# Software pipeline of the prefix-sum stage reworked: new stage order, double-buffered `ex`, in-place scan with a `carry` column

A Trainium2 kernel in raw Bass, reviewed for correctness before it was run.

## The reference

~~~python
import numpy as np
import jax
import jax.numpy as jnp
def _softmax(x, axis=-1):
    return jax.nn.softmax(x, axis=axis)
def _gelu(x):
    return jax.nn.gelu(x, approximate=True)
def _silu(x):
    return jax.nn.silu(x)
def _sigmoid(x):
    return jax.nn.sigmoid(x)
def _layernorm(x, axis=-1, eps=1e-05):
    m = jnp.mean(x, axis=axis, keepdims=True)
    v = jnp.var(x, axis=axis, keepdims=True)
    return (x - m) / jnp.sqrt(v + eps)
def _scatter_add(tgt, idx, src, axis=0):
    return tgt.at[idx].add(src)
def _segment_sum(src, seg, n):
    return jax.ops.segment_sum(src, seg, n)
kernel_name = 'mk_prb_d1_jaxref_r4_50d9b7'
def setup_inputs(seed: int=0):
    np.random.seed(seed)
    _w = jnp.asarray
    def _L0_attn_setup():
        import jax, jax.numpy as jnp
        import numpy as np
        B, T, D = (8, 1024, 256)
        key = jax.random.key(seed)
        ks = jax.random.split(key, 7)
        s1 = 1.0 / np.sqrt(D)
        return {'x': jax.random.normal(ks[0], (B, T, D), dtype=jnp.float32), 'W1': jax.random.normal(ks[1], (D, D), dtype=jnp.float32) * s1, 'b1': jnp.zeros((D,), dtype=jnp.float32), 'w2': jax.random.normal(ks[2], (1, D), dtype=jnp.float32) * s1, 'b2': jnp.zeros((1,), dtype=jnp.float32), 'Wc': jax.random.normal(ks[3], (D, 2 * D), dtype=jnp.float32) * (1.0 / np.sqrt(2 * D)), 'bc': jnp.zeros((D,), dtype=jnp.float32)}
    _L0_attn_in = _L0_attn_setup()
    def _L0_ffn_setup():
        import jax, jax.numpy as jnp
        import numpy as np
        DIM = 256
        HIDDEN = 768
        SCALE = 1.0 / 127.0
        def _dequant(w_int, dtype):
            return w_int.astype(dtype) * jnp.asarray(SCALE, dtype)
        key = jax.random.key(seed)
        k_x, k_g, k_u, k_d = jax.random.split(key, 4)
        x = jax.random.normal(k_x, (4, 512, DIM), dtype=jnp.float32)
        w_gate = jax.random.randint(k_g, (HIDDEN, DIM), -127, 128, dtype=jnp.int32)
        w_up = jax.random.randint(k_u, (HIDDEN, DIM), -127, 128, dtype=jnp.int32)
        w_down = jax.random.randint(k_d, (DIM, HIDDEN), -127, 128, dtype=jnp.int32)
        return {'x': x, 'w_gate': w_gate, 'w_up': w_up, 'w_down': w_down}
    _L0_ffn_in = _L0_ffn_setup()
    _d = {'L0_attn_x': _L0_attn_in['x'], 'L0_attn_W1': _L0_attn_in['W1'], 'L0_attn_b1': _L0_attn_in['b1'], 'L0_attn_w2': _L0_attn_in['w2'], 'L0_attn_b2': _L0_attn_in['b2'], 'L0_attn_Wc': _L0_attn_in['Wc'], 'L0_attn_bc': _L0_attn_in['bc'], 'L0_ffn_w_gate': _L0_ffn_in['w_gate'], 'L0_ffn_w_up': _L0_ffn_in['w_up'], 'L0_ffn_w_down': _L0_ffn_in['w_down']}
    _x0 = _d['L0_attn_x']
    _d['L0_attn_x'] = jax.random.normal(jax.random.fold_in(jax.random.key(seed), 1), (2, 4096, 256), dtype=_x0.dtype)
    del _x0
    return _d
def reference(L0_attn_x, L0_attn_W1, L0_attn_b1, L0_attn_w2, L0_attn_b2, L0_attn_Wc, L0_attn_bc, L0_ffn_w_gate, L0_ffn_w_up, L0_ffn_w_down):
    def _L0_attn_ref(x, W1, b1, w2, b2, Wc, bc):
        import jax, jax.numpy as jnp
        import numpy as np
        B, T, D = (8, 1024, 256)
        h = jnp.tanh(jnp.einsum('btd,ed->bte', x, W1) + b1)
        s = (jnp.einsum('btd,od->bto', h, w2) + b2)[..., 0]
        m = jnp.max(s, axis=1, keepdims=True)
        e = jnp.exp(s - m)
        num = jnp.cumsum(e[..., None] * x, axis=1)
        den = jnp.cumsum(e, axis=1)[..., None]
        ctx = num / den
        combined = jnp.concatenate((ctx, x), axis=2)
        out = jnp.tanh(jnp.einsum('btk,dk->btd', combined, Wc) + bc)
        return out
    def _L0_ffn_ref(x, w_gate, w_up, w_down):
        import jax, jax.numpy as jnp
        import numpy as np
        DIM = 256
        HIDDEN = 768
        SCALE = 1.0 / 127.0
        def _dequant(w_int, dtype):
            return w_int.astype(dtype) * jnp.asarray(SCALE, dtype)
        wg = _dequant(w_gate, x.dtype)
        wu = _dequant(w_up, x.dtype)
        wd = _dequant(w_down, x.dtype)
        gate = jnp.einsum('bsd,hd->bsh', x, wg)
        up = jnp.einsum('bsd,hd->bsh', x, wu)
        h = jax.nn.silu(gate) * up
        return jnp.einsum('bsh,dh->bsd', h, wd)
    x = L0_attn_x
    xn = _layernorm(x, axis=-1)
    x = x + _L0_attn_ref(xn, L0_attn_W1, L0_attn_b1, L0_attn_w2, L0_attn_b2, L0_attn_Wc, L0_attn_bc) + _L0_ffn_ref(xn, L0_ffn_w_gate, L0_ffn_w_up, L0_ffn_w_down)
    return x
_drawn_inputs = setup_inputs
def setup_inputs(seed=0):
    import zlib
    import numpy as np
    out = dict(_drawn_inputs(seed))
    spreads = {'L0_attn_b1': (0.0, 0.1), 'L0_attn_bc': (0.0, 0.1)}
    factors = {}
    for name, (base, spread) in spreads.items():
        noise = np.random.default_rng([zlib.crc32(name.encode()), seed]).standard_normal(out[name].shape)
        drawn = base * np.exp(spread * noise) if base else spread * noise
        out[name] = jnp.asarray(drawn.astype(out[name].dtype))
    for name, factor in factors.items():
        out[name] = (out[name] * factor).astype(out[name].dtype)
    return out
~~~

## The kernel before

This version passed the check below.

Parts that the change does not touch are left out, as marked.

~~~python
from contextlib import ExitStack
import numpy as np
import concourse.bass as bass
from concourse import mybir
F32 = mybir.dt.float32
F16 = mybir.dt.float16
BF16 = mybir.dt.bfloat16
I32 = mybir.dt.int32
ALU = mybir.AluOpType
ACT = mybir.ActivationFunctionType
AX = mybir.AxisListType
P = 128
SEQS, SEQ_LEN, D, HID = 2, 4096, 256, 768
TOKENS = SEQS * SEQ_LEN
BLK = 512
PAIR = 2 * P
NBLK = TOKENS // BLK
BLK_SEQ = SEQ_LEN // BLK
TILES = TOKENS // P
TILES_SEQ = SEQ_LEN // P
KD = D // P
KH = HID // P
EPS = 1e-5
INV127 = float(np.float32(1.0 / 127.0))
INT_LIMIT = 127.0
FLOAT_LIMIT = 8.0
X_UP = 1024.0
W_UP = 4096.0
H_UP = 0.5
BANKS = 8
TH_RING = 3
STAT_GROUPS = [[0], [1], [2], [3, 4], [5, 6], [7, 8], [9, 10], [11, 12], [13, 14, 15]]
def plan_order():
    def spread(into, what):
        mixed, n = [], 0
        for m, st in enumerate(into):
            mixed.append(st)
            while n < len(what) and (n + 1) * len(into) <= (m + 1) * len(what):
                mixed.append(what[n])
                n += 1
        return mixed + what[n:]
    def stats(g):
        return [("B", i) for i in STAT_GROUPS[g]] + [("T", g)] if g < len(STAT_GROUPS) else []
    def turn(i):
        return [st for pr in range(2) for st in [("Lb", i, pr)] + ([("La", i + 1, pr)] if i + 1 < NBLK else [])]
    def products(i):
        return [("S", i, 0), ("S", i, 1)]
    def scores(i):
        return [("St", i, 0), ("St", i, 1), ("Sv", i, 0), ("Sv", i, 1)]
    def pool(i):
        c = [[("C", i - 1, 0)], [("C", i - 1, 1)]] if i else [[], []]
        end = [[("Ct", i - 1, 0)], [("Ct", i - 1, 1)]] if i else [[], []]
        return ([("N0", i), ("N", i, 0), ("N", i, 1)] + c[0] + [("Nd", i, 0)] + c[1] + [("Nd", i, 1)]
                + end[0] + [("Nl", i, 0)] + end[1] + [("Nl", i, 1)])
    fill = {k: [] for k in range(NBLK)}
    for k in range(8):
        a, b = 2 * k + 1, 2 * k + 2
        fill[k] += spread(turn(a), stats(k + 3)) + products(a)
        if b < NBLK:
            fill[k] += spread(turn(b), scores(a)) + products(b)
        fill[k + 1] += scores(min(b, NBLK - 1))
    for n in range(3):
        fill[5 + n] = fill[5 + n][:4] + pool(n) + fill[5 + n][4:]
    rest_pools = [st for n in range(3, NBLK) for st in pool(n)]
    for k in range(8, NBLK):
        fill[k] += rest_pools[len(rest_pools) * (k - 8) // 8:len(rest_pools) * (k - 7) // 8]
    softmax = {}
    for seq, tiles in enumerate(((24, 26, 27, 29), (50, 52, 54, 56))):
        for m, tile in enumerate(tiles):
            softmax[tile] = (f"M{m}", seq)
    order = []
    for k in range(NBLK):
        rest = fill[k] + ([("C", k, 0), ("C", k, 1), ("Ct", k, 0), ("Ct", k, 1)] if k == NBLK - 1 else [])
        first = FIRST_FILL if k == 0 else 0
        for j in range(KH):
            order.append(("G", k, j))
            if j == 0 and k:
                order.append(("Gf", k - 1))
            if j == 1 and k:
                order += [("D", k - 1, 0), ("D", k - 1, 1)]
            if KH * k + j in softmax:
                order.append(softmax[KH * k + j])
            done = max(0, j - first)
            if j >= first:
                order += rest[len(rest) * done // (KH - first):len(rest) * (done + 1) // (KH - first)]
    last = NBLK - 1
    return order[:-4] + [("Gf", last)] + order[-4:] + [("D", last, 0), ("D", last, 1)]
FIRST_FILL = 2
ORDER = [("Lb", 0, 0), ("Lb", 0, 1), ("B", 1), ("T", 1), ("S", 0, 0), ("S", 0, 1), ("St", 0, 0), ("St", 0, 1),
         ("Sv", 0, 0), ("Sv", 0, 1), ("W", 0), ("B", 2), ("T", 2), ("La", 1, 0), ("La", 1, 1)] + plan_order()
def plan_banks():
    groups = []
    for st in ORDER:
        kind, i = st[0], st[1]
        if kind in ("Lb", "S", "D", "C", "M1", "M2", "M3"):
            groups.append(st)
        elif kind == "G":
            groups += [("Gg",) + st[1:], ("Gu",) + st[1:]]
        elif kind == "N0":
            groups += [("Ne", i), ("Nr", i)]
    return groups
GROUPS = plan_banks()
GROUP_NO = {g: n for n, g in enumerate(GROUPS)}
TANHS = [st for st in ORDER if st[0] in ("S", "C")]
TANH_NO = {g: n for n, g in enumerate(TANHS)}
def block_kernel(nc, x, w1, wc, wg, wu, wd, biases, w2b2_in, ident_in, tri_in, fold_in, out):
    with ExitStack() as ctx:
        def sb(name, shape, dt):
            return ctx.enter_context(nc.sbuf_tensor(name, shape, dt))
        def sem(name):
            return ctx.enter_context(nc.semaphore(name))
        bank = [ctx.enter_context(nc.psum_tensor(f"bank{n}", [P, BLK], F32)) for n in range(BANKS)]
        xres = sb("xres", [P, TILES, D], F32)
        xt = sb("xt", [P, KD * TOKENS], F32)
        xt32 = xt[:, :].rearrange("p (k t) -> p k t", k=KD)
        xt16 = xt[:, :].bitcast(F16).rearrange("p (s k t) -> p s k t", s=2, k=KD)
        WD_SHARE = KH * D * 2 // 3
        n_int, n_w1, n_wc = KH * D, KD * D, 2 * KD * D
        wide = sb("wide", [P, 3 * n_int + n_w1 + n_wc], F32)
        wg32, wu32, wd32 = (wide[:, n * n_int:(n + 1) * n_int] for n in range(3))
        w1_32 = wide[:, 3 * n_int:3 * n_int + n_w1].rearrange("p (k n) -> p k n", k=KD)
        wc_32 = wide[:, 3 * n_int + n_w1:].rearrange("p (k n) -> p k n", k=2 * KD)
        narrow = sb("narrow", [P, 3 * n_int + 2 * (n_w1 + n_wc)], F16)
        wg16, wu16, wd16 = (narrow[:, n * n_int:(n + 1) * n_int] for n in range(3))
        w1_16 = narrow[:, 3 * n_int:3 * n_int + 2 * n_w1].rearrange("p (s k n) -> p s k n", s=2, k=KD)
        wc_16 = narrow[:, 3 * n_int + 2 * n_w1:].rearrange("p (s k n) -> p s k n", s=2, k=2 * KD)
        H_RING = 8
        h16 = wide[:, 0:H_RING * BLK].bitcast(F16).rearrange("p (s r t) -> p s r t", s=2, r=H_RING)
        h32 = wide[:, H_RING * BLK:(H_RING + 2) * BLK].rearrange("p (r t) -> p r t", r=2)
        H_RING_WIDE = 7
        hw = narrow[:, 0:H_RING_WIDE * 2 * BLK].bitcast(F32).rearrange("p (r t) -> p r t", r=H_RING_WIDE)
        xnat = sb("xnat", [P, 2, 2, D], F32)
        sg = sb("sg", [P, 2, BLK], F32)
        th = sb("th", [P, TH_RING, BLK], F32)
        erow = sb("erow", [P, BLK], F32)
        rrow = sb("rrow", [P, BLK], F32)
        ex = sb("ex", [P, KD, BLK], F32)
        num = sb("num", [P, KD, BLK], F32)
        cparts = sb("cparts", [P, KD * BLK], F32)
        c32 = cparts[:, :].rearrange("p (k t) -> p k t", k=KD)
        c16 = cparts[:, :].bitcast(F16).rearrange("p (s k t) -> p s k t", s=2, k=KD)
        ident = sb("ident", [P, P], F32)
        ident_b = sb("ident_b", [P, P], BF16)
        tri = sb("tri", [P, P], F32)
        ones = sb("ones", [P, P], F32)
        fold = sb("fold", [3 * TILES_SEQ, TILES_SEQ], BF16)
        w2b2 = sb("w2b2", [P, D + 1], F32)
        w2b, b2b = w2b2[:, 0:D], w2b2[:, D:D + 1]
        bias = sb("bias", [P, 2 * D], F32)
        stats = sb("stats", [P, 4, 6], F32)
        mv = sb("mv", [P, TILES, 2], F32)
        rstd = sb("rstd", [P, TILES], F32)
        newton = sb("newton", [P, TILES], F32)
        veps = sb("veps", [P, TILES], F32)
        seed = sb("seed", [P, TILES], I32)
        one = sb("one", [P, 1], F32)
        limit = sb("limit", [P, 1], F32)
        spare = sb("spare", [P, SEQS], F32)
        score = sb("score", [P, TILES], F32)
        ee = sb("ee", [P, TILES], F32)
        sm = sb("sm", [P, 8, TILES_SEQ + 1], F32)
        mxb = sb("mxb", [P, P], F32)
# ... lines 163 to 165 left out
        flag = sb("flag", [1, 1], I32)
        s_x = [sem(f"s_x{i}") for i in range(NBLK)]
        s_w1, s_wc, s_wg, s_wu, s_wd, s_cst = map(sem, ("s_w1", "s_wc", "s_wg", "s_wu", "s_wd", "s_cst"))
        s_bias = sem("s_bias")
        s_out = sem("s_out")
        v_set, v_ok, v_flag, v_bn, v_mv, v_rs, v_rs0, v_xn, v_xlo, v_sb, v_s, v_h, v_hlo, v_d, v_num, v_ctx, \
            v_yb, v_m, v_w = map(sem, ("v_set", "v_ok", "v_flag", "v_bn", "v_mv", "v_rs", "v_rs0", "v_xn",
                                       "v_xlo", "v_sb", "v_s", "v_h", "v_hlo", "v_d", "v_num", "v_ctx", "v_yb",
                                       "v_m", "v_w"))
        a_ok, a_x, a_s, a_sg, a_h, a_er, a_c, a_y, a_e, a_w = map(
            sem, ("a_ok", "a_x", "a_s", "a_sg", "a_h", "a_er", "a_c", "a_y", "a_e", "a_w"))
        p_ok, p_x, p_s, p_g, p_u, p_d, p_y, p_er, p_m = map(
            sem, ("p_ok", "p_x", "p_s", "p_g", "p_u", "p_d", "p_y", "p_er", "p_m"))
        g_set, g_rs, g_x, g_ex, g_clo, g_y, g_w = map(sem, ("g_set", "g_rs", "g_x", "g_ex", "g_clo", "g_y", "g_w"))
        N_CONST = 4
        M_STEPS = 14
        M_MAX, M_NEG, M_DEN, M_PARTS, M_T = 3, 4, 7, 13, 14
        NEWTON, SEED_STEPS = 3, 3
        ROOT_STEPS = 1 + 4 * NEWTON
        MAGIC = float(0x5F3759DF)
        A_W, V_W, G_W = 3, 1, 2
        def half(t):
            return t.rearrange("p (a n) -> p a n", a=2)
        def tokens(i, pr):
            return slice(i * BLK + pr * PAIR, i * BLK + (pr + 1) * PAIR)
        block = ctx.enter_context(nc.Block())
        class Program:
            def __init__(self, wide_operands):
                self.wide = wide_operands
                if wide_operands:
# ... lines 196 to 199 left out
                    self.weights_ready = {"G": [(a_w, A_W + 1), (v_w, V_W + 1)], "D": [(g_w, G_W + 1)]}
                else:
                    self.passes, self.passes_int = [(0, 0), (1, 0), (0, 1)], [(0, 0), (1, 0)]
                    self.x_up, self.w_up = X_UP, W_UP
# ... lines 204 to 210 left out
            def xn(self, s, k, t):
                return xt32[:, k, t] if self.wide else xt16[:, s, k, t]
            def ctx(self, s, k, t):
                return c32[:, k, t] if self.wide else c16[:, s, k, t]
            def w1(self, s, k):
                return w1_32[:, k, :] if self.wide else w1_16[:, s, k, :]
            def wc(self, s, k):
                return wc_32[:, k, :] if self.wide else wc_16[:, s, k, :]
            def up(self, which, k, j):
                w = (wg32, wu32) if self.wide else (wg16, wu16)
                return w[which][:, k * HID + j * P:k * HID + (j + 1) * P]
            def down(self, k):
                return (wd32 if self.wide else wd16)[:, k * D:(k + 1) * D]
            def h(self, s, n, t):
                return hw[:, n % self.h_ring, t] if self.wide else h16[:, s, n % self.h_ring, t]
            def x_ready(self, i, pr):
                return (a_x if self.wide else v_xlo), 2 * i + pr + 1
            def h_ready(self, n):
                return (v_h if self.wide else v_hlo), n + 1
            def ctx_ready(self, i, k):
                return (a_c if self.wide else g_clo), KD * i + k + 1
            def freed(self, g):
                kind, i = g[0], g[1]
# ... lines 234 to 263 left out
        def _(sp):
# ... lines 265 to 281 left out
            for i in range(NBLK):
                for pr in range(2):
                    sp.wait_ge(g_y if i < NBLK - 1 else v_d, 2 * i + pr + 1)
                    sp.dma_start(token_rows(out, i, pr),
                                 xres[:, 4 * i + 2 * pr:4 * i + 2 * pr + 2, :]).then_inc(s_out, 16)
            sp.wait_ge(s_out, 16 * 2 * NBLK)
        def turn(pe, i, pr):
            b = bank_of(("Lb", i, pr))
            pe.wait_ge(v_xn, 2 * i + pr + 1)
# ... lines 291 to 295 left out
        def tensor_program(pe, pg):
# ... lines 297 to 301 left out
            def stage(st):
# ... lines 303 to 330 left out
                elif kind == "D":
# ... lines 332 to 334 left out
                    for t in range(2):
                        tok = slice(pr * PAIR + t * P, pr * PAIR + (t + 1) * P)
                        todo = [(k, s) for k in range(KH) for s in pg.passes_int]
                        for n, (k, (sh, sw)) in enumerate(todo):
                            mm = pe.matmul(b[:, t * D:(t + 1) * D], pg.h(sh, KH * i + k, tok), pg.down(k),
                                           start=n == 0, stop=n == len(todo) - 1)
                    mm.then_inc(p_d, 1)
                elif kind == "N0":
                    seq, t0 = i // BLK_SEQ, (i % BLK_SEQ) * (BLK // P)
                    if i % BLK_SEQ == 0:
                        pe.wait_ge(v_m, M_STEPS * seq + M_T)
                    for q, name in enumerate(("Ne", "Nr")):
                        b = open_bank((name, i))
                        for t in range(BLK // P):
                            mm = pe.matmul(b[:, t * P:(t + 1) * P],
                                           fold[:, t0 + t:t0 + t + 1].to_broadcast([3 * TILES_SEQ, P]),
                                           erT[:, seq, q, :], start=True, stop=True)
                        mm.then_inc(p_er, 1)
                elif kind == "C":
                    pr = st[2]
                    b = open_bank(st)
                    pe.wait_ge(*pg.ctx_ready(i, KD - 1))
                    for t in range(2):
                        blk = slice(pr * PAIR + t * P, pr * PAIR + (t + 1) * P)
                        tok = slice(i * BLK + blk.start, i * BLK + blk.stop)
                        dst = b[:, t * D:(t + 1) * D]
                        todo = [(k, s) for k in range(2 * KD) for s in pg.passes]
                        for n, (k, (sx, sw)) in enumerate(todo):
                            lhs = pg.ctx(sx, k, blk) if k < KD else pg.xn(sx, k - KD, tok)
                            mm = pe.matmul(dst, lhs, pg.wc(sw, k), start=n == 0, stop=n == len(todo) - 1)
                    mm.then_inc(p_y, 1)
                elif kind == "M1":
# ... lines 367 to 369 left out
                elif kind == "M2":
# ... lines 371 to 373 left out
                    pe.matmul(b[:, 0:TILES_SEQ], tri[:, :], e, start=True, stop=True)
                    pe.matmul(b[:, TILES_SEQ:2 * TILES_SEQ], ones[:, :], e,
                              start=True, stop=True).then_inc(p_m, 1)
                elif kind == "M3":
# ... lines 378 to 385 left out
            for st in ORDER:
                if st[0] not in seen:
                    seen.add(st[0])
                    for s, count in pg.weights_ready.get(st[0], ()):
                        pe.wait_ge(s, count)
                stage(st)
        def scalar_program(act, pg):
            def h_hi(i, j):
# ... lines 394 to 399 left out
                act.wait_ge(v_h, n + 1)
                act.activation(pg.h(0, n, slice(0, BLK)), h32[:, n % 2, :], ACT.Copy).then_inc(a_h, 1)
            def stage(st):
                kind, i = st[0], st[1]
                if kind == "W" and pg.wide:
                    act.activation(wg32, wg32.bitcast(I32), ACT.Copy, scale=INV127).then_inc(a_w, 1)
                elif kind == "Lb":
                    pr = st[2]
                    act.wait_ge(p_x, 2 * i + pr + 1)
                    dst = xt32[:, :, tokens(i, pr)] if pg.wide else xt16[:, 0, :, tokens(i, pr)]
                    act.activation(dst, half(bank_of(st)[:, :]), ACT.Copy, scale=pg.x_up).then_inc(a_x, 1)
                elif kind in ("St", "Ct"):
                    pr, t = st[2], th[:, TANH_NO[(kind[0],) + st[1:]] % TH_RING, :]
                    act.wait_ge(v_sb if kind == "St" else v_yb, 2 * i + pr + 1)
                    act.activation(t, t, ACT.Tanh).then_inc(a_s if kind == "St" else a_y, 1)
                elif kind == "G":
                    j = st[2]
                    n = KH * i + j
                    if n >= 2:
                        act.wait_ge(v_h, n - 1)
                    act.wait_ge(p_g, n + 1)
                    act.activation(sg[:, n % 2, :], bank_of(("Gg", i, j))[:, :], ACT.Silu,
                                   scale=pg.silu_scale).then_inc(a_sg, 1)
                    if j and not pg.wide:
                        h_hi(i, j - 1)
                elif kind == "Gf" and not pg.wide:
                    h_hi(i, KH - 1)
                elif kind == "N0":
                    if i:
                        act.wait_ge(g_ex, KD * i)
                    act.wait_ge(p_er, 2 * i + 1)
                    act.activation(erow[:, :], bank_of(("Ne", i))[:, :], ACT.Copy).then_inc(a_er, 1)
                    if i:
                        act.wait_ge(v_ctx, KD * i)
                    act.wait_ge(p_er, 2 * i + 2)
                    act.activation(rrow[:, :], bank_of(("Nr", i))[:, :], ACT.Copy).then_inc(a_er, 1)
                elif kind == "Nl":
                    k = st[2]
                    if i:
                        act.wait_ge(p_y, 2 * i)
                    act.wait_ge(v_ctx, KD * i + k + 1)
                    act.activation(pg.ctx(0, k, slice(0, BLK)), ex[:, k, :], ACT.Copy).then_inc(a_c, 1)
                elif kind == "M1":
                    act.wait_ge(v_m, M_STEPS * i + M_NEG)
                    act.activation(ee[:, i * TILES_SEQ:(i + 1) * TILES_SEQ], sm[:, 0, 0:TILES_SEQ],
                                   ACT.Exp, bias=sm[:, 7, 1:2]).then_inc(a_e, 1)
                    act.activation(spare[:, i:i + 1], one[:, :], ACT.Silu)
            for st in ORDER:
                stage(st)
        def vector_stats(dve, i):
            dve.wait_ge(s_x[i], 16)
            if i:
                dve.wait_ge(v_mv, i)
            for t in range(4):
                ins = dve.bn_stats(stats[:, t, :], xres[:, 4 * i + t, :])
            ins.then_inc(v_bn, 1)
            dve.wait_ge(v_bn, i + 1)
            for t in range(4):
                ins = dve.bn_aggr(mv[:, 4 * i + t, :], stats[:, t, :])
            ins.then_inc(v_mv, 1)
        def columns(g):
            return slice(4 * STAT_GROUPS[g][0], 4 * STAT_GROUPS[g][-1] + 4)
        def root_seed(dve, g):
            t, n = columns(g), [SEED_STEPS * g]
            def step(ins):
                n[0] += 1
# ... lines 466 to 469 left out
            step(dve.tensor_scalar(seed[:, t], veps[:, t].bitcast(I32), 1, None, ALU.logical_shift_right))
            step(dve.tensor_scalar(rstd[:, t].bitcast(I32), seed[:, t], -1.0, MAGIC, ALU.mult, ALU.add))
        def root_newton(eng, s, g, done):
            t, n = columns(g), [done]
# ... lines 474 to 477 left out
            eng.wait_ge(v_rs, SEED_STEPS * (g + 1))
            step(eng.tensor_scalar(veps[:, t], veps[:, t], -0.5, 0.0, ALU.mult, ALU.add))
            for _ in range(NEWTON):
                step(eng.tensor_tensor(newton[:, t], rstd[:, t], rstd[:, t], ALU.mult))
                step(eng.tensor_tensor(newton[:, t], newton[:, t], veps[:, t], ALU.mult))
                step(eng.tensor_scalar(newton[:, t], newton[:, t], 1.0, 1.5, ALU.mult, ALU.add))
                step(eng.tensor_tensor(rstd[:, t], rstd[:, t], newton[:, t], ALU.mult))
        def root_ready(i):
            g = next(g for g, blocks in enumerate(STAT_GROUPS) if i in blocks)
            return (v_rs0, ROOT_STEPS) if g == 0 else (g_rs, ROOT_STEPS * g)
        def vector_normalise(dve, i, pr):
            n = 2 * i + pr
# ... lines 490 to 493 left out
            for t in range(2):
                c = 4 * i + 2 * pr + t
                ins = dve.tensor_scalar(xnat[:, pr, t, :], xres[:, c, :], mv[:, c, 0:1], rstd[:, c:c + 1],
                                        ALU.subtract, ALU.mult)
            ins.then_inc(v_xn, 1)
        def vector_program(dve, pg):
            def h_lo(i, j):
                n = KH * i + j
                dve.wait_ge(a_h, n + 1)
                dve.tensor_tensor(pg.h(1, n, slice(0, BLK)), h32[:, n % 2, :], pg.h(0, n, slice(0, BLK)),
                                  ALU.subtract).then_inc(v_hlo, 1)
            def softmax_start(b):
# ... lines 506 to 513 left out
                step(dve.tensor_reduce(sm[:, 7, 0:1], sm[:, 0, 0:TILES_SEQ], AX.X, ALU.max), 2)
                step(dve.tensor_copy(mxb[:, :], sm[:, 7, 0:1].to_broadcast([P, P])), 3)
            def softmax_max(b):
                dve.wait_ge(p_m, 3 * b + 1)
                dve.tensor_reduce(sm[:, 7, 1:2], bank_of(("M1", b))[:, 0:P], AX.X, ALU.max,
                                  negate=True).then_inc(v_m, 1)
            def softmax_sums(b):
# ... lines 521 to 526 left out
                before, den, r1, r2 = (sm[:, q, :] for q in range(1, 5))
                ts = slice(0, TILES_SEQ)
                dve.wait_ge(p_m, 3 * b + 2)
                dve.memset(before[:, 0:1], 0.0).then_inc(v_m, 1)
                n[0] += 1
                step(dve.tensor_tensor_scan(before[:, 1:TILES_SEQ + 1],
                                            ones[:, 0:TILES_SEQ], m[:, TILES_SEQ:2 * TILES_SEQ],
                                            0.0, ALU.mult, ALU.add))
                step(dve.tensor_tensor(den[:, ts], m[:, ts], before[:, ts], ALU.add))
                step(dve.reciprocal(den[:, ts], den[:, ts]))
# ... lines 537 to 552 left out
            def stage(st):
                kind, i = st[0], st[1]
                if kind == "W" and pg.wide:
                    dve.wait_ge(g_w, 1)
                    dve.tensor_scalar(wu32, wu32.bitcast(I32), INV127, None, ALU.mult).then_inc(v_w, 1)
                elif kind == "W":
                    dve.wait_ge(a_w, 3)
                    dve.scalar_tensor_tensor(out=wc_16[:, 1, :, :], in0=wc_32, scalar=W_UP,
                                             in1=wc_16[:, 0, :, :], op0=ALU.mult,
                                             op1=ALU.subtract).then_inc(v_w, 1)
                elif kind == "B":
# ... lines 564 to 566 left out
                elif kind == "La":
                    vector_normalise(dve, i, st[2])
                elif kind == "Lb" and not pg.wide:
                    pr = st[2]
                    dve.wait_ge(a_x, 2 * i + pr + 1)
                    dve.scalar_tensor_tensor(out=xt16[:, 1, :, tokens(i, pr)], in0=half(bank_of(st)[:, :]),
                                             scalar=X_UP, in1=xt16[:, 0, :, tokens(i, pr)],
                                             op0=ALU.mult, op1=ALU.subtract).then_inc(v_xlo, 1)
                elif kind in ("S", "C"):
                    which, pr, n = "SC".index(kind), st[2], TANH_NO[st]
# ... lines 577 to 582 left out
                    dve.scalar_tensor_tensor(out=half(th[:, n % TH_RING, :]), in0=half(bank_of(st)[:, :]),
                                             scalar=pg.tanh_scale, in1=row.to_broadcast([P, 2, D]),
                                             op0=ALU.mult, op1=ALU.add).then_inc((v_sb, v_yb)[which], 1)
                elif kind == "Sv":
                    pr, n = st[2], TANH_NO[("S",) + st[1:]]
                    dve.wait_ge(a_s, 2 * i + pr + 1)
                    for t in range(2):
                        c = 4 * i + 2 * pr + t
                        h = th[:, n % TH_RING, t * D:(t + 1) * D]
                        ins = dve.tensor_tensor_reduce(h, h, w2b, 1.0, 0.0, ALU.mult, ALU.add,
                                                       score[:, c:c + 1])
                    ins.then_inc(v_s, 1)
                elif kind == "G":
                    j = st[2]
                    n = KH * i + j
                    if pg.wide:
# ... lines 599 to 601 left out
                        if n >= H_RING_WIDE:
                            dve.wait_ge(p_d, 2 * ((n - H_RING_WIDE) // KH + 1))
                        dst = pg.h(0, n, slice(0, BLK))
                    else:
                        if n == 0:
                            dve.wait_ge(a_w, A_W)
                            dve.wait_ge(g_w, G_W)
                            dve.wait_ge(v_w, V_W)
                        if n >= 2:
                            dve.wait_ge(v_hlo, n - 1)
                        dst = h32[:, n % 2, :]
                    dve.wait_ge(a_sg, n + 1)
                    dve.wait_ge(p_u, n + 1)
                    dve.scalar_tensor_tensor(out=dst, in0=bank_of(("Gu", i, j))[:, :], scalar=pg.up_scale,
                                             in1=sg[:, n % 2, :], op0=ALU.mult, op1=ALU.mult).then_inc(v_h, 1)
                    if j and not pg.wide:
                        h_lo(i, j - 1)
                elif kind == "Gf" and not pg.wide:
                    h_lo(i, KH - 1)
                elif kind == "D":
                    pr = st[2]
                    dve.wait_ge(p_d, 2 * i + pr + 1)
                    if i == NBLK - 1:
                        dve.wait_ge(g_y, 2 * i + pr + 1)
                    t = xres[:, 4 * i + 2 * pr:4 * i + 2 * pr + 2, :].rearrange("p t d -> p (t d)")
                    dve.scalar_tensor_tensor(out=t, in0=bank_of(st)[:, :], scalar=pg.down_scale, in1=t,
                                             op0=ALU.mult, op1=ALU.add).then_inc(v_d, 1)
                elif kind == "Nd":
                    k = st[2]
                    n = KD * i + k + 1
                    dve.wait_ge(g_ex, n)
                    if i:
                        dve.wait_ge(v_ctx, n - KD)
                    first = i % BLK_SEQ == 0
                    dve.tensor_tensor_scan(num[:, k, :], ones[:, 0:1].to_broadcast([P, BLK]), ex[:, k, :],
                                           0.0 if first else num[:, k, BLK - 1:BLK],
                                           ALU.mult, ALU.add).then_inc(v_num, 1)
                    dve.wait_ge(v_num, n)
                    dve.wait_ge(a_er, 2 * i + 2)
                    dve.tensor_tensor(ex[:, k, :], num[:, k, :], rrow[:, :], ALU.mult).then_inc(v_ctx, 1)
                elif kind == "M0":
                    softmax_start(i)
                elif kind == "M1":
                    softmax_max(i)
                elif kind == "M2":
                    softmax_sums(i)
                elif kind == "M3":
                    softmax_rows(i)
            for st in ORDER:
                stage(st)
        def pool_program(pool, pg):
            if pg.wide:
                pool.tensor_scalar(wd32, wd32.bitcast(I32), INV127, 0.0, ALU.mult, ALU.add).then_inc(g_w, 1)
            for st in ORDER:
                if st[0] == "T":
                    root_newton(pool, g_rs, st[1], ROOT_STEPS * (st[1] - 1))
                elif st[0] == "Nl" and not pg.wide:
                    _, i, k = st
                    pool.wait_ge(a_c, KD * i + k + 1)
                    pool.tensor_tensor(c16[:, 1, k, :], ex[:, k, :], c16[:, 0, k, :],
                                       ALU.subtract).then_inc(g_clo, 1)
                elif st[0] == "Ct":
                    _, i, pr = st
                    pool.wait_ge(a_y, 2 * i + pr + 1)
                    if i < NBLK - 1:
                        pool.wait_ge(v_d, 2 * i + pr + 1)
                    t = xres[:, 4 * i + 2 * pr:4 * i + 2 * pr + 2, :].rearrange("p t d -> p (t d)")
                    pool.tensor_tensor(t, t, th[:, TANH_NO[("C", i, pr)] % TH_RING, :], ALU.add).then_inc(g_y, 1)
                if st[0] != "N":
                    continue
                _, i, k = st
                n = KD * i + k + 1
                tok = slice(i * BLK, (i + 1) * BLK)
                pool.wait_ge(*pg.x_ready(i, 1))
                if i:
                    pool.wait_ge(*pg.ctx_ready(i - 1, k))
                if pg.wide:
                    src = xt32[:, k, tok]
                else:
                    pool.tensor_tensor(ex[:, k, :], xt16[:, 0, k, tok], xt16[:, 1, k, tok],
                                       ALU.add).then_inc(g_x, 1)
                    pool.wait_ge(g_x, n)
                    src = ex[:, k, :]
                pool.wait_ge(a_er, 2 * i + 1)
                pool.tensor_tensor(ex[:, k, :], src, erow[:, :], ALU.mult).then_inc(g_ex, 1)
        def branch(eng, program, who):
            eng.wait_ge(v_flag, 1)
            narrow_ok = who.value_load(flag[0:1, 0:1], min_val=0, max_val=1)
            with who.If(narrow_ok == 1):
                program(eng, Program(False))
            with who.Else():
                program(eng, Program(True))
        def check_reduce(dve, n, w, axis):
            return dve.tensor_reduce(guard[:, n:n + 1], w, axis, ALU.max, apply_absolute_value=True)
        @block.scalar
        def _(act):
            def excess(w, n):
                beyond = num[:, :, :].rearrange("p k t -> p (k t)").bitcast(BF16)[:, 0:w.shape[1]]
                for side, sign in enumerate((1.0, -1.0)):
                    if n + side > 2:
                        act.wait_ge(a_ok, n + side - 2)
                    act.activation(beyond, w.bitcast(I32), ACT.Relu, bias=limit[:, 0:1], scale=sign,
                                   accum_out=guard[:, n + side:n + side + 1]).then_inc(a_ok, 1)
            act.wait_ge(v_set, 1)
            act.activation(spare[:, 0:1], one[:, :], ACT.Silu)
            act.wait_ge(s_wg, 16)
            excess(wg32, 2)
            act.wait_ge(s_w1, 16)
            act.activation(w1_16[:, 0, :, :], w1_32, ACT.Copy, scale=W_UP).then_inc(a_w, 1)
            act.activation(wg16, wg32.bitcast(I32), ACT.Copy).then_inc(a_w, 1)
            act.wait_ge(s_wc, 16)
            act.activation(wc_16[:, 0, :, :], wc_32, ACT.Copy, scale=W_UP).then_inc(a_w, 1)
            act.wait_ge(s_wd, 16)
            excess(wd32[:, WD_SHARE:], 4)
            branch(act, scalar_program, nc.scalar)
        @block.tensor
        def _(pe):
            pe.wait_ge(g_set, 1)
            turn(pe, 0, 0)
            turn(pe, 0, 1)
            pe.wait_ge(v_ok, 1)
            pe.matmul(bank[BANKS - 1][:, 0:1], ones[:, :], guard[:, 8:9], start=True, stop=True).then_inc(p_ok, 1)
            branch(pe, tensor_program, nc.tensor)
        @block.gpsimd
        def _(pool):
            pool.wait_ge(s_cst, 16 * N_CONST)
            pool.tensor_copy(ident_b[:, :], ident[:, :]).then_inc(g_set, 1)
            for weight, copy, loaded in ((wu32, wu16, s_wu), (wd32, wd16, s_wd)):
                pool.wait_ge(loaded, 16)
                pool.tensor_scalar(copy, weight.bitcast(I32), 1.0, 0.0, ALU.mult, ALU.add).then_inc(g_w, 1)
            branch(pool, pool_program, nc.gpsimd)
        @block.vector
        def _(dve):
            dve.memset(limit[:, :], -INT_LIMIT)
            dve.memset(one[:, :], 1.0).then_inc(v_set, 1)
            dve.memset(ones[:, :], 1.0).then_inc(v_set, 1)
            n = [2]
            def step(ins):
# ... lines 740 to 755 left out
            dve.scalar_tensor_tensor(out=w1_16[:, 1, :, :], in0=w1_32, scalar=W_UP, in1=w1_16[:, 0, :, :],
                                     op0=ALU.mult, op1=ALU.subtract).then_inc(v_w, 1)
            dve.wait_ge(s_wd, 16)
            step(check_reduce(dve, 7, wd32[:, 0:WD_SHARE].bitcast(I32), AX.X))
            dve.tensor_scalar(guard[:, 6:8], guard[:, 6:8], INT_LIMIT, None, ALU.is_le)
            dve.wait_ge(a_ok, 4)
            step(dve.tensor_scalar(guard[:, 2:6], guard[:, 2:6], 0.0, None, ALU.is_le))
            dve.tensor_reduce(guard[:, 8:9], guard[:, 0:8], AX.X, ALU.min).then_inc(v_ok, 1)
            dve.wait_ge(g_set, 1)
            dve.wait_ge(p_ok, 1)
            dve.tensor_scalar(flag[:, :], bank[BANKS - 1][0:1, 0:1], P - 0.5, None, ALU.is_gt).then_inc(v_flag, 1)
            branch(dve, vector_program, nc.vector)
def kernel(**inputs):
# ... lines 769 to 772 left out
    arrays = {
# ... lines 774 to 781 left out
        "ident": np.eye(P, dtype=np.float32),
        "tri": np.triu(np.ones((P, P), np.float32)),
        "fold": (np.arange(rows)[:, None] % TILES_SEQ == np.arange(TILES_SEQ)[None, :])
        .astype(mybir.dt.np(BF16)),
# ... lines 786 to 788 left out
    args = [nc.dram_tensor("in_" + name, v.shape, mybir.dt.from_np(v.dtype), kind="ExternalInput").ap()
            for name, v in arrays.items()]
    out = nc.dram_tensor("out_y", (TOKENS, D), F32, kind="ExternalOutput").ap()
    block_kernel(nc, *args, out)
    r = run_bass_kernel_spmd(nc, [{"in_" + name: v for name, v in arrays.items()}], core_ids=[0])
    return r.results[0]["out_y"].reshape(a["L0_attn_x"].shape)
~~~

## The change

The change deepens the software pipeline around the weighted prefix sum. In one `pool(c)` turn, block c is weighted, block c-1 is scanned and split, and block c-2 goes through the output product. `ex` gets two slots, and the scan runs in place with its last column saved in `carry`, so `num` disappears and SBUF use stays almost level. Scores are issued further behind their products, and the down projection moves after the second slice of filler work, so that engines wait less on one another.

~~~diff
--- before.py
+++ after.py
@@ -46,27 +46,26 @@
     def products(i):
         return [("S", i, 0), ("S", i, 1)]
     def scores(i):
         return [("St", i, 0), ("St", i, 1), ("Sv", i, 0), ("Sv", i, 1)]
-    def pool(i):
-        c = [[("C", i - 1, 0)], [("C", i - 1, 1)]] if i else [[], []]
-        end = [[("Ct", i - 1, 0)], [("Ct", i - 1, 1)]] if i else [[], []]
-        return ([("N0", i), ("N", i, 0), ("N", i, 1)] + c[0] + [("Nd", i, 0)] + c[1] + [("Nd", i, 1)]
-                + end[0] + [("Nl", i, 0)] + end[1] + [("Nl", i, 1)])
+    def pool(c):
+        steps = [("Nd", c - 1, 0), ("C", c - 2, 0), ("Nd", c - 1, 1), ("C", c - 2, 1), ("N0", c),
+                 ("Nl", c - 1, 0), ("Nl", c - 1, 1), ("N", c, 0), ("Ct", c - 2, 0), ("N", c, 1), ("Ct", c - 2, 1)]
+        return [st for st in steps if 0 <= st[1] < NBLK]
     fill = {k: [] for k in range(NBLK)}
     for k in range(8):
         a, b = 2 * k + 1, 2 * k + 2
-        fill[k] += spread(turn(a), stats(k + 3)) + products(a)
-        if b < NBLK:
-            fill[k] += spread(turn(b), scores(a)) + products(b)
-        fill[k + 1] += scores(min(b, NBLK - 1))
-    for n in range(3):
-        fill[5 + n] = fill[5 + n][:4] + pool(n) + fill[5 + n][4:]
-    rest_pools = [st for n in range(3, NBLK) for st in pool(n)]
+        fill[k] += spread(turn(a), (scores(a - 2) if k else []) + stats(k + 3)) + (products(a - 1) if k else [])
+        fill[k] += spread(turn(b) if b < NBLK else [], scores(a - 1) if k else [])
+        if k >= FIRST_POOL:
+            fill[k] += pool(k - FIRST_POOL)
+        fill[k] += products(a)
+    turns = [st for c in range(8 - FIRST_POOL, NBLK + 1) for st in pool(c)]
+    fill[8] += scores(NBLK - 1)
     for k in range(8, NBLK):
-        fill[k] += rest_pools[len(rest_pools) * (k - 8) // 8:len(rest_pools) * (k - 7) // 8]
+        fill[k] += turns[len(turns) * (k - 8) // 8:len(turns) * (k - 7) // 8]
     softmax = {}
-    for seq, tiles in enumerate(((24, 26, 27, 29), (50, 52, 54, 56))):
+    for seq, tiles in enumerate(((26, 28, 30, 32), (50, 52, 54, 56))):
         for m, tile in enumerate(tiles):
             softmax[tile] = (f"M{m}", seq)
     order = []
     for k in range(NBLK):
@@ -75,18 +74,19 @@
         for j in range(KH):
             order.append(("G", k, j))
             if j == 0 and k:
                 order.append(("Gf", k - 1))
-            if j == 1 and k:
-                order += [("D", k - 1, 0), ("D", k - 1, 1)]
             if KH * k + j in softmax:
                 order.append(softmax[KH * k + j])
             done = max(0, j - first)
             if j >= first:
                 order += rest[len(rest) * done // (KH - first):len(rest) * (done + 1) // (KH - first)]
+            if j == 1 and k:
+                order += [("D", k - 1, 0), ("D", k - 1, 1)]
     last = NBLK - 1
     return order[:-4] + [("Gf", last)] + order[-4:] + [("D", last, 0), ("D", last, 1)]
 FIRST_FILL = 2
+FIRST_POOL = 5
 ORDER = [("Lb", 0, 0), ("Lb", 0, 1), ("B", 1), ("T", 1), ("S", 0, 0), ("S", 0, 1), ("St", 0, 0), ("St", 0, 1),
          ("Sv", 0, 0), ("Sv", 0, 1), ("W", 0), ("B", 2), ("T", 2), ("La", 1, 0), ("La", 1, 1)] + plan_order()
 def plan_banks():
     groups = []
@@ -133,10 +133,10 @@
         sg = sb("sg", [P, 2, BLK], F32)
         th = sb("th", [P, TH_RING, BLK], F32)
         erow = sb("erow", [P, BLK], F32)
         rrow = sb("rrow", [P, BLK], F32)
-        ex = sb("ex", [P, KD, BLK], F32)
-        num = sb("num", [P, KD, BLK], F32)
+        ex = sb("ex", [P, 2, KD, BLK], F32)
+        carry = sb("carry", [P, KD], F32)
         cparts = sb("cparts", [P, KD * BLK], F32)
         c32 = cparts[:, :].rearrange("p (k t) -> p k t", k=KD)
         c16 = cparts[:, :].bitcast(F16).rearrange("p (s k t) -> p s k t", s=2, k=KD)
         ident = sb("ident", [P, P], F32)
@@ -437,9 +437,9 @@
                     k = st[2]
                     if i:
                         act.wait_ge(p_y, 2 * i)
                     act.wait_ge(v_ctx, KD * i + k + 1)
-                    act.activation(pg.ctx(0, k, slice(0, BLK)), ex[:, k, :], ACT.Copy).then_inc(a_c, 1)
+                    act.activation(pg.ctx(0, k, slice(0, BLK)), ex[:, i % 2, k, :], ACT.Copy).then_inc(a_c, 1)
                 elif kind == "M1":
                     act.wait_ge(v_m, M_STEPS * i + M_NEG)
                     act.activation(ee[:, i * TILES_SEQ:(i + 1) * TILES_SEQ], sm[:, 0, 0:TILES_SEQ],
                                    ACT.Exp, bias=sm[:, 7, 1:2]).then_inc(a_e, 1)
@@ -629,17 +629,20 @@
                 elif kind == "Nd":
                     k = st[2]
                     n = KD * i + k + 1
                     dve.wait_ge(g_ex, n)
-                    if i:
-                        dve.wait_ge(v_ctx, n - KD)
+                    t = ex[:, i % 2, k, :]
                     first = i % BLK_SEQ == 0
-                    dve.tensor_tensor_scan(num[:, k, :], ones[:, 0:1].to_broadcast([P, BLK]), ex[:, k, :],
-                                           0.0 if first else num[:, k, BLK - 1:BLK],
+                    if not first:
+                        dve.wait_ge(v_num, 2 * (n - KD))
+                    dve.tensor_tensor_scan(t, ones[:, 0:1].to_broadcast([P, BLK]), t,
+                                           0.0 if first else carry[:, k:k + 1],
                                            ALU.mult, ALU.add).then_inc(v_num, 1)
-                    dve.wait_ge(v_num, n)
+                    dve.wait_ge(v_num, 2 * n - 1)
+                    dve.tensor_copy(carry[:, k:k + 1], t[:, BLK - 1:BLK]).then_inc(v_num, 1)
+                    dve.wait_ge(v_num, 2 * n)
                     dve.wait_ge(a_er, 2 * i + 2)
-                    dve.tensor_tensor(ex[:, k, :], num[:, k, :], rrow[:, :], ALU.mult).then_inc(v_ctx, 1)
+                    dve.tensor_tensor(t, t, rrow[:, :], ALU.mult).then_inc(v_ctx, 1)
                 elif kind == "M0":
                     softmax_start(i)
                 elif kind == "M1":
                     softmax_max(i)
@@ -657,9 +660,9 @@
                     root_newton(pool, g_rs, st[1], ROOT_STEPS * (st[1] - 1))
                 elif st[0] == "Nl" and not pg.wide:
                     _, i, k = st
                     pool.wait_ge(a_c, KD * i + k + 1)
-                    pool.tensor_tensor(c16[:, 1, k, :], ex[:, k, :], c16[:, 0, k, :],
+                    pool.tensor_tensor(c16[:, 1, k, :], ex[:, i % 2, k, :], c16[:, 0, k, :],
                                        ALU.subtract).then_inc(g_clo, 1)
                 elif st[0] == "Ct":
                     _, i, pr = st
                     pool.wait_ge(a_y, 2 * i + pr + 1)
@@ -672,19 +675,20 @@
                 _, i, k = st
                 n = KD * i + k + 1
                 tok = slice(i * BLK, (i + 1) * BLK)
                 pool.wait_ge(*pg.x_ready(i, 1))
-                if i:
-                    pool.wait_ge(*pg.ctx_ready(i - 1, k))
+                dst = ex[:, i % 2, k, :]
+                if i >= 2:
+                    pool.wait_ge(*pg.ctx_ready(i - 2, k))
                 if pg.wide:
                     src = xt32[:, k, tok]
                 else:
-                    pool.tensor_tensor(ex[:, k, :], xt16[:, 0, k, tok], xt16[:, 1, k, tok],
+                    pool.tensor_tensor(dst, xt16[:, 0, k, tok], xt16[:, 1, k, tok],
                                        ALU.add).then_inc(g_x, 1)
                     pool.wait_ge(g_x, n)
-                    src = ex[:, k, :]
+                    src = dst
                 pool.wait_ge(a_er, 2 * i + 1)
-                pool.tensor_tensor(ex[:, k, :], src, erow[:, :], ALU.mult).then_inc(g_ex, 1)
+                pool.tensor_tensor(dst, src, erow[:, :], ALU.mult).then_inc(g_ex, 1)
         def branch(eng, program, who):
             eng.wait_ge(v_flag, 1)
             narrow_ok = who.value_load(flag[0:1, 0:1], min_val=0, max_val=1)
             with who.If(narrow_ok == 1):
@@ -695,9 +699,9 @@
             return dve.tensor_reduce(guard[:, n:n + 1], w, axis, ALU.max, apply_absolute_value=True)
         @block.scalar
         def _(act):
             def excess(w, n):
-                beyond = num[:, :, :].rearrange("p k t -> p (k t)").bitcast(BF16)[:, 0:w.shape[1]]
+                beyond = ex[:, 0, :, :].rearrange("p k t -> p (k t)").bitcast(BF16)[:, 0:w.shape[1]]
                 for side, sign in enumerate((1.0, -1.0)):
                     if n + side > 2:
                         act.wait_ge(a_ok, n + side - 2)
                     act.activation(beyond, w.bitcast(I32), ACT.Relu, bias=limit[:, 0:1], scale=sign,
~~~

## The check

The check is the build for the chip, then a run in the instruction-level simulator with its race detector on. The run must end, and the outputs must be finite and agree with the reference within bounds. The ways it can end:

A. it passes
B. a data race: two accesses to the same memory (SBUF, PSUM or DRAM) that nothing orders, a PSUM bank conflict among them
C. a semaphore race: a wait that different increments can meet, or an increment or clear that is not ordered with a wait and can change what the wait sees
D. deadlock or hang: instructions wait on each other for ever, whether the build finds the cycle, the simulator stops, or the run times out
E. NaN or inf turns up in an output or on the way
F. wrong values: finite, but they differ from the reference by more than the check allows
G. a read of memory that was never written or still holds another tile's data, or an access out of bounds
H. the build refuses the kernel: no space, an operand or instruction that the hardware rules do not allow, or a check of the builder such as low-precision accumulation
I. the chip stops the program with an error

## The review, before the run

The main risk is the new `ORDER`. Every compute engine walks it, so a wait on a later stage could hang. The other risk is reuse of `ex`, `carry` and the `th` ring.

**`pool(c)` dependencies.**
- `N0(c)` on ScalarE waits `g_ex >= KD*c` and `v_ctx >= KD*c`. These come from N(c-1) in `pool(c-1)` and Nd(c-1), listed earlier in `pool(c)`.
- `Nl(c-1)` waits `p_y >= 2*(c-1)`. C(c-2,0) and C(c-2,1) both precede it.
- C(c-2) needs `g_clo` from Nl(c-2), in the previous turn.
- The filter `0 <= st[1] < NBLK` trims both ends. `pool(16)` still holds Nd, Nl for block 15 and C, Ct for block 14. Block 15's C and Ct are appended, and they are exactly the last four entries: slice 19..23 of 23.

**`th` ring, three slots.** S(0..14) take numbers 0..29, C(0,0) and C(0,1) take 30 and 31, S(15) takes 32 and 33, and C(1) starts at 34.
- S(i,1) needs Sv(i-1,0). `scores(2k-1)` precedes `products(2k)`, and `scores(2k)` precedes `products(2k+1)`.
- C(0,0) needs Sv(13,1), S(15,1) needs Ct(0,0), and C(1,1) needs Sv(15,0). All come earlier.

**Softmax placement.** `fill[4]` has 23 entries. Sv(7,1) is index 6, the last of slice 3..7 at j=1, and M0 follows G(4,2) at tile 26. There is no slack, but the order is right. `fill[8]` has 22 entries with Sv(15,1) at index 3, before tile 50. N0(0) falls at k=5, j=5, after M3 at tile 32. N0(8) falls at k=11, after tile 56.

**Moved D.**
- The narrow ring of 8 first needs D(k-1) in `h_hi(k,2)`, issued at G(k,3), and D(k-1) is listed before G(k,2).
- Ct(14) is in slice j=4 of k=15, after D(14). Ct(13) is in k=15 and D(13) in k=14.
- In the wide program VectorE waits for D(k-1) inside G(k,1), so TensorE must run the slice before D without newer VectorE work. Those groups use banks freed before G(k,1), and their inputs are older. The reference weights select the narrow path anyway.

**PSUM.** Each bank's consumer belongs to the same stage as its producer. The visible design opens a group after its predecessor eight groups earlier, so a topological order remains.

**`ex`.** VectorE scans after `g_ex >= n`. ScalarE reads after `v_ctx`, and GpSimd reads after `a_c`. N(i) overwrites slot i%2 only after `ctx_ready(i - 2, k)`. In the narrow path that is `g_clo`, which already follows `a_c` and `v_ctx`.

**`carry` and `v_num`.** Each Nd adds two. The copy waits `2*n - 1`, the multiply waits `2*n`, and the next block waits `2*(n - KD)`. Blocks 0 and 8 start from 0.0. These waits matter for the copy's read of the scan's output and for the next block's read of `carry`, because the VectorE page of the Trainium skill says that program order alone does not make a same-engine read after write safe. The in-place scan reads each element before replacing it.

**`erow`, `rrow`, `cparts`.** All remain single-buffered. `g_ex`, `v_ctx` and `p_y` guard their reuse, and those counters still rise in block order.

**Startup scratch.** `beyond` now lies in `ex[:, 0]`: 1024 fp32 make 2048 bf16 columns, and at most 1536 are used. GpSimd's first write follows `v_flag`, which follows `a_ok >= 4`.

**Space.** `num` gives 4 KiB to `ex`, and `carry` adds 8 bytes. The total is roughly 207 KiB per partition, against the about 208 KiB that the SBUF page gives as usable. The margin is small, but the previous version fitted.

**Numerics.** The same fp32 scan and multiplies run in the same order per element.

The least trusted place is the hand-placed schedule, above all M0 at tile 26 directly behind Sv(7,1), together with the omitted ring and bank helpers.

A 88%, B 3%, C 1%, D 4%, E 0.5%, F 1%, G 0.5%, H 1.5%, I 0.5%

Forecast: A

## The result

The version passed the check.

## Why

The pass shows that the build accepted the kernel, the run ended, the race detector reported nothing and the values agreed. The reasons below come from the code. No earlier try and no run with a part left out is shown.

**Scan in place.** The old kernel kept the raw running sum in `num`. Now `dve.tensor_tensor(t, t, rrow[:, :], ALU.mult)` overwrites it, so the last column must be saved first. The order is scan, `dve.wait_ge(v_num, 2 * n - 1)`, copy into `carry`, `dve.wait_ge(v_num, 2 * n)`, multiply. Each `Nd` adds two to `v_num`, so before step n the count is 2(n-1) and both targets are exact. Copying after the multiply would have carried a normalised sum into the next block and given wrong values (not run).

**Two slots of `ex`.** Scan, normalise, both `Nl` readers and the `N` writer all index with `i % 2`. Before `N` for block i writes, `pool.wait_ge(*pg.ctx_ready(i - 2, k))` asks for the slot's last reader. In the narrow program that is `g_clo`, which GpSimd raises after reading `ex` and after its wait on `a_c`. One reader left on a fixed slot would have taken the other block's data in half of the blocks (not run).

**Single buffers.** `erow`, `rrow` and `cparts` were not doubled. ScalarE's `N0` for block c waits for `g_ex` and `v_ctx` at `KD*c`. Its `Nl` for block c-1 waits for `p_y` at 2(c-1). In `pool(c)` both `Nd` of block c-1 stand before `N0` of block c, and both `C` of block c-2 stand before `Nl` of block c-1. `N` of block c-1 is in the previous turn. The waits therefore look back in `ORDER`.

**Softmax start.** `fill[4]` has 23 entries, cut at 0, 3, 7, 11, 15, 19 and 23. `("Sv", 7, 1)` is entry 6, the last of the slice at j=1. Tile 26 is k=4, j=2, and its `M0` is appended before that slice's fill. With the old tile 24, `M0` would have stood in `ORDER` before the `Sv` stages of block 7. VectorE would then have reached the maximum over the scores before it had produced them. A wait on them would have hung, and no wait would have read unwritten scores (not run; the opening of `softmax_start` is among the left-out lines).

**`th` ring.** `C` of block 0 takes numbers 30 and 31 and `S` of block 15 takes 32 and 33. Number 33 needs slot 30 back, released by `("Ct", 0, 0)`, which `pool(2)` lists before `products(15)`.

**Later `D`.** In the narrow ring of eight, the first tile of block k that needs `D` of block k-1 is j=2, written at stage `G(k, 3)`. `D` stands after the fill of j=1, so it comes first.

**Startup scratch.** `beyond` now lies where GpSimd later writes. `v_flag` follows `p_ok`, `v_ok` and VectorE's `dve.wait_ge(a_ok, 4)`, which covers all four scratch writes.

**Not settled.** Only one side of `branch` runs. The reference weights should choose the narrow program, but part of the guard code is left out. The wide program would then be built and not run; there VectorE waits at `G(k, 1)` for a `D` that stands after it in `ORDER`, as it did before, but now with a slice of fill between. `freed` and the bank helpers are also left out, so PSUM reuse rests on the pass. Whether the new schedule is faster is not shown.

## On a chip

The pass leaves open whether a scan whose output is its own input behaves on silicon as the simulator models it, and whether the new order saves any time; nothing shown settles either. The wide program also remains open on a chip if, as the code suggests, the reference weights select the narrow one.

## The review in hindsight

The forecast was right. The deciding step was to count the schedule out instead of trusting the new plan: "Sv(7,1) is index 6, the last of slice 3..7 at j=1, and M0 follows G(4,2) at tile 26." That closed the tightest place and showed why the first sequence's softmax tile numbers had to move with the scores. The `th` numbering through 30 to 34 and the exact `v_num` targets closed the suspicions over the `th` ring and `carry` with numbers.

The review also checked the second user of the changed memory, the `beyond` scratch, and traced its order through `a_ok` and `v_flag`.

Two conclusions rested on less. The wide ring was argued in general terms ("Those groups use banks freed before G(k,1), and their inputs are older") without counting the groups in a slice. If groups take the eight banks in turn, at most five groups between `Gu` and the two `D` groups keep their bank predecessors older than `Gu`, and the slices are that short. PSUM reuse relied on the visible design because the helper is left out.

## What to carry to other kernels

When one stage list drives every engine, a reordering can be checked by listing, for each wait, the stage that raises it: check that it stands earlier, or in the same stage without a cycle, and trace engine by engine any wait that looks forward; hand-placed positions such as tile numbers must be recounted against the new slices. When a buffer is made to serve in place, find every value that the old separate buffer kept alive, and check that it is saved, behind a semaphore wait, before the overwrite. When a buffer gains a second slot, check the index at every reader and writer, including scratch uses in the startup code, and check that buffers left single still have waits that look back.
